# A change to a kernel

A Trainium2 kernel in raw Bass. Each change is traced through the code before it is run; then its result is given, and at the end why.

## The kernel

This version passes the check below. Parts that the changes do not touch are left out, as marked.

~~~python
import concourse.bass as bass
from concourse import mybir
from contextlib import ExitStack
class At:
    def __init__(self, i, c):
        self.i, self.c = i, c
    def lin(self, k, c0=0):
        c = k * self.c + c0
        return c if isinstance(self.i, int) else self.i * (2 * k) + c
    def half(self, k, back, c0=0):
        c = k * ((self.c - back) // 2) + c0
        return c if isinstance(self.i, int) else self.i * k + c
def adaln_kernel(nc, x, A, B, C, gamma, beta, wf, uf, bf, wi, ui, bi, wc, uc, bc, wo, uo, bo, in_c, cond, wmod, out):
# ... lines 14 to 19 left out
    P = 128
    NB, S, D = x.shape
    K = P // NB
    L = S // K
    H = D // P
    SKIP = 16
    PAIRS = L // 2
    SP0 = SKIP // 2
    RP1 = PAIRS - SP0
    W = 2 * D
# ... lines 30 to 34 left out
    LATE = ["wf", "wi", "wc", "uf", "ui", "uc", "wo", "uo"]
    LOADS = {1: ["B", "A", "wmod", "C"], 2: ["affine"], 3: ["wf"], 4: ["wi"], 5: ["wc"], 6: ["bias"],
             7: ["uf"], 8: ["ui"], 9: ["uc", "tabs"], 10: ["wo"], 11: ["uo"]}
    RAW = 12
    TB = 16
    NT = L // TB
    HT = TB // 2
    POS = TB * K
    ML = 8
    XL = 10
    OL = XL + 9
    NU = NT * NB
    U0 = UNITS1 - RP1 - R1LAG
# ... lines 48 to 56 stand in the diff
    wmod_v = wmod.rearrange("(k p) n -> p k n", p=P)
    h_park = nc.dram_tensor("h_park", [L, P, D], f32, kind="Internal").ap()
    h_park_t = h_park.rearrange("t (b k) d -> b t k d", b=NB)
    rows_d = nc.dram_tensor("rows_d", [NB, 4, D], f32, kind="Internal").ap()
    ctx = ExitStack()
    with ctx:
        def sb(name, shape, dt=f32):
            return ctx.enter_context(nc.sbuf_tensor(name, shape, dt))
        def sem(name):
            return ctx.enter_context(nc.semaphore(name))
        ident = sb("ident", [P, P])
        ones = sb("ones", [P, 1])
        mhalf = sb("mhalf", [P, 2])
        epst = sb("epst", [P, 2])
        AT = sb("AT", [P, H, D])
        uoT = sb("uoT", [P, H, D])
        SPLIT = ["C", "wf", "wi", "wc", "uf", "ui", "uc", "wo"]
# ... lines 74 to 86 left out
        hsh = sb("hsh", [P, 2, H, NB, HT, K], f32r)
# ... lines 88 to 91 left out
        wx = sb("wx", [P, NWX, W])
# ... lines 93 to 96 left out
        gf = sb("gf", [P, H, POS])
        gg = sb("gg", [P, H, POS])
        cst = sb("cst", [P, H, POS])
        chi = sb("chi", [P, H, POS], f32r)
        clo = sb("clo", [P, H, POS], f32r)
        uvec = sb("uvec", [P, W])
        tA = sb("tA", [P, 2, W])
        tW = sb("tW", [P, 2, D])
# ... lines 105 to 120 left out
        cnt = sb("cnt", [P, 1])
        miss = sb("miss", [1, 1])
# ... lines 123 to 151 left out
        psR, psC, psT, psF, psI, psG, psW, psO = (bank(n) for n in (
            "psR", "psC", "psT", "psF", "psI", "psG", "psW", "psO"))
        BANK = {"B": psI, "A": psG, "C": psI}
# ... lines 155 to 207 left out
        s_tG = [sem(f"s_tG{i}") for i in range(2)]
        s_h = [sem(f"s_hin{i}") for i in range(3)]
        s_r = sem("s_r")
        s_pre = sem("s_pre")
# ... lines 212 to 216 left out
        s_z = sem("s_z")
# ... lines 218 to 236 left out
        s_lo = sem("s_lo")
        s_gate = [sem(f"s_gate{i}") for i in range(3)]
        s_f = sem("s_f")
        s_i = sem("s_i")
        s_g = sem("s_g")
        s_fc = sem("s_fc")
        s_ig = sem("s_ig")
        s_c = sem("s_c")
        s_chi = sem("s_chi")
        s_clo = sem("s_clo")
        s_U = sem("s_U")
        s_u = sem("s_u")
        s_W = sem("s_W")
        s_wx = sem("s_wx")
# ... lines 251 to 257 stand in the diff
        s_out = sem("s_out")
        k_diff = sem("k_diff")
        k_sum = sem("k_sum")
        k_flag = sem("k_flag")
        s_apart = sem("s_apart")
        of_start = [*q_w.values(), *q_wm, q_cond, q_affine, q_bias, q_wT, q_whi, q_wcopy, q_wlo, q_lT, q_lhi, q_llo, q_sig,
                    q_silu, q_scTp, q_scT, q_mod, q_tab, q_rows, q_sbc, q_wob, q_wobr, q_wobd, q_gb, q_shr, q_shc, q_bias0,
                    *a_x, a_stats, a_mv, a_ve, a_rstd, a_tmp, a_h, *a_park, a_T, a_hT,
                    a_hl, a_sc, a_B, a_xb, a_r, a_pre, a_tanh, a_end]
# ... lines 267 to 273 stand in the diff
            return list(zip(cuts, cuts[1:] + [end]))
        RUNS1 = ranges([*range(max(LOADS) + 2), *range(RP1, UNITS1)], UNITS1)
# ... lines 276 to 288 left out
        def has(ref, first, n):
            return first <= ref < first + n
# ... lines 291 to 300 left out
        def tiles_of(n):
            b = n % NB
            return state[:, (n // NB) * HT * W:(n // NB + 1) * HT * W].rearrange("p (j b d) -> p j b d", j=2, b=NB)[:, :, b, :]
        def two(t):
            return t.rearrange("p (j d) -> p j d", j=2)
        def both(t):
# ... lines 307 to 323 stand in the diff
            eng.sem_inc(s_apart, 1)
        def rounds(eng, body, name):
            left = eng.alloc_register("rounds_" + name)
            eng.reg_mov(left, K)
            with eng.Fori(0, left) as r:
                body()
                eng.wait_ge(k_flag, 1)
                eng.reg_mov(left, eng.value_load(again[0:1, 0:1], min_val=0, max_val=K))
# ... lines 332 to 335 left out
        def _(sp):
            weights = dict(zip(("A", "B", "C", "wf", "wi", "wc", "uf", "ui", "uc", "wo", "uo"),
                               (A, B, C, wf, wi, wc, uf, ui, uc, wo, uo)))
            def load(what):
# ... lines 340 to 342 left out
                elif what == "affine":
                    for dst, src in ((gamma_b, gamma), (beta_b, beta), (bo_b, bo)):
                        sp.dma_start(dst, src.rearrange("(o n) -> o n", o=1).broadcast_to([P, D])).then_inc(q_affine, 16)
                elif what == "bias":
                    for j, src in enumerate((bf, bi, bc)):
                        sp.dma_start(bias[:, j, :], src.rearrange("(m p) -> p m", p=P),
# ... lines 349 to 351 left out
                elif what == "tabs":
                    sp.wait_ge(q_tab, 16)
                    for i in range(3):
                        sp.dma_start(rows_d[:, i, :], rows[0:P:K, i, :]).then_inc(q_rows, 16)
# ... lines 356 to 370 left out
            def clear(sems):
                for s in sems:
                    sp.sem_clear(s)
# ... lines 374 to 376 left out
            def load_h(c):
                T, j, b, _ = CSEQ[c]
                if c >= 3:
                    sp.wait_ge(s_z, c - 2)
# ... lines 381 to 392 left out
            def load_w(n):
                if n == 0:
                    sp.wait_ge(q_wobd, 16)
                if n >= 2:
                    sp.wait_ge(s_wx, n - 1)
                sp.dma_start(tW[:, n % 2, :], rows_d[n % NB:n % NB + 1, 3, :].broadcast_to([P, D])).then_inc(s_tW[n % 2], 16)
            def load_g(o):
                if o >= 2:
                    sp.wait_ge(s_ob, o - 1)
                sp.dma_start(tG[:, o % 2, :], rows_d[o % NB:o % NB + 1, 2, :].broadcast_to([P, D])).then_inc(s_tG[o % 2], 16)
            def load_last():
                sp.wait_ge(s_z, len(CSEQ))
                sp.wait_ge(s_x1, NU)
                for i in range(3):
                    sp.dma_start(two(hin[:, i, :]), rows_d[2 * i:2 * i + 2, 2, :].rearrange("(o b) d -> o b d", o=1)
                                 .broadcast_to([P, 2, D])).then_inc(s_tL, 16)
# ... lines 409 to 415 stand in the diff
            def unit2(u):
                if u == U0:
# ... lines 418 to 424 left out
                for c, (_, _, _, at) in enumerate(CSEQ):
                    if c >= 5 and at == u + 2:
                        load_h(c)
                if has(u, ML + 1, NU - 2):
                    load_x(u - ML + 1)
                if u == XL:
                    sp.wait_ge(q_wobr, 1)
                    sp.dma_start(rows_d[:, 3, :], rows[0:P:K, 3, :]).then_inc(q_wobd, 16)
                    load_w(0)
                if has(u, XL, NU - 1):
                    load_w(u - XL + 1)
                if has(u, OL - 1, LAST):
# ... lines 437 to 443 stand in the diff
            left = sp.alloc_register("rounds_sp")
            sp.reg_mov(left, K)
            with sp.Fori(0, left) as r:
# ... lines 447 to 451 left out
                sp.wait_ge(a_T, PAIRS)
                sp.wait_ge(a_tmp, 2 * PAIRS)
# ... lines 454 to 466 stand in the diff
            pool.memset(ident[:, :], 0.0).then_inc(q_ident, 1)
            pool.wait_ge(q_ident, 1)
            pool.affine_select(out=ident[:, :], in_=ident[:, :], compare_op=ALU.not_equal, fill=1.0, base=0,
                               pattern=[[-1, P]], channel_multiplier=1).then_inc(q_ident, 1)
            pool.memset(mhalf[:, :], -0.5).then_inc(q_ident, 1)
            pool.memset(ones[:, :], 1.0).then_inc(q_ident, 1)
# ... lines 473 to 476 left out
            def weight(i, name):
                pool.wait_ge(q_wcopy, i + 1)
                pool.wait_ge(q_whi, EARLY.index(name) + 1)
                pool.tensor_tensor(wlo[name][:, :, :], whole(name), whi[name][:, :, :].bitcast(f32),
                                   ALU.subtract).then_inc(q_wlo, 1)
            def unit1(v, ref):
                if has(ref, 1, PAIRS):
                    pool.wait_ge(a_mv, v.lin(2))
                    pool.tensor_tensor(ve[:, :], mv[:, :, 1], epst[:, :], ALU.add).then_inc(a_ve, 1)
# ... lines 486 to 489 left out
                    for tt in range(2):
                        pool.wait_ge(a_sc, v.lin(2, tt - 1))
                        h = htok[:, (ref - 1) % 2, tt * D:(tt + 1) * D]
                        pool.tensor_tensor(h, h, sa, ALU.add).then_inc(a_h, 1)
# ... lines 494 to 504 left out
            def xg_of(m):
                pool.wait_ge(s_x[m % 2], 32 * (m // 2 + 1))
                pool.wait_ge(s_tA[m % 2], 16 * (m // 2 + 1))
                xg = two(xin[:, m % 2, :])
                pool.tensor_tensor(xg, xg, both(tA[:, m % 2, D:W]), ALU.add).then_inc(s_xg, 1)
            def unit2(u):
                m, o = u - ML, u - OL
                norm = has(m, 0, NU)
# ... lines 513 to 517 left out
                if norm:
                    pool.wait_ge(s_mvA, 2 * m + 2)
                    pool.tensor_tensor(veA[:, :], mvA[:, :, 1], epst[:, :], ALU.add).then_inc(s_veA, 1)
                    pool.wait_ge(s_veA, m + 1)
                    pool.wait_ge(s_zn, 2 * m)
                    pool.tensor_tensor(rstdA[:, :], veA[:, :], mhalf[:, :], ALU.pow).then_inc(s_rA, 1)
# ... lines 524 to 535 stand in the diff
                    pool.wait_ge(s_zn, 2 * m + 2)
                    pool.tensor_tensor(two(zn[:, :]), two(zn[:, :]), both(tA[:, m % 2, 0:D]), ALU.mult).then_inc(s_zg, 1)
                if has(u, U0, PAIRS - U0) and u != ML:
                    if o >= 0:
                        pool.wait_ge(s_fin, o + 1)
                    elif norm:
                        pool.wait_ge(s_x1, m + 1)
                    low(u)
                if has(o + 1, 0, LAST):
                    if o >= 0:
                        pool.wait_ge(s_fin, o + 1)
                    pool.wait_ge(s_wx, o + 2)
                    pool.wait_ge(s_u, (o + 1) // NB + 1)
                    t = wx[:, (o + 1) % NWX, :]
                    pool.tensor_tensor(t, t, uvec[:, :], ALU.add).then_inc(s_ua, 1)
                if norm:
                    pool.wait_ge(s_mvB, 2 * m + 2)
                    pool.tensor_tensor(veB[:, :], mvB[:, :, 1], epst[:, :], ALU.add).then_inc(s_veB, 1)
                    pool.wait_ge(s_veB, m + 1)
                    pool.wait_ge(s_xn, 2 * m)
                    pool.tensor_tensor(rstdB[:, :], veB[:, :], mhalf[:, :], ALU.pow).then_inc(s_rB, 1)
                    pool.wait_ge(s_rB, m + 1)
                    pool.wait_ge(s_ngB, m + 1)
# ... lines 559 to 569 stand in the diff
            act.wait_ge(q_ident, 7)
            act.activation(cnt[:, :], ones[:, :], ACT.Sigmoid).then_inc(q_table, 1)
            act.wait_ge(q_table, 1)
            def weight(name):
                act.wait_ge(q_wT, EARLY.index(name) + 1)
                src = BANK[name][:, :].rearrange("p (k d) -> p k d", k=H)
                if name in whi:
                    act.activation(whole(name), src, ACT.Copy).then_inc(q_wcopy, 1)
                dst = whi[name] if name in whi else AT
                act.activation(dst[:, :, :], src, ACT.Copy).then_inc(q_whi, 1)
            def late(i):
                act.wait_ge(q_lT, i + 1)
                dst = whi[LATE[i]] if LATE[i] in whi else uoT
                act.activation(dst[:, :, :], LBANK[i % 2][:, :].rearrange("p (k d) -> p k d", k=H), ACT.Copy).then_inc(q_lhi, 1)
# ... lines 584 to 588 left out
            def tanhs(v, tt):
                for m in range(H):
                    act.wait_ge(a_pre, v.lin(4, -4 * R1LAG + 2 * tt + m + 1))
                    act.activation(hs[:, m, :, tt, :], by_chunk(pre[:, m * P:(m + 1) * P]), ACT.Tanh).then_inc(a_tanh, 1)
# ... lines 593 to 635 left out
            def high(p):
# ... lines 637 to 640 left out
                act.activation(pair_of(hsh[:, j], t), pair_of(hs, 2 * p % 4), ACT.Copy).then_inc(s_hsh, 1)
            def normal(dst, m, nm, rstd, done):
                for j in range(2):
                    act.activation(dst[:, j * D:(j + 1) * D], tiles_of(m)[:, j, :], ACT.Identity, bias=nm[:, j:j + 1],
# ... lines 645 to 649 left out
            def ng_of(m):
                act.wait_ge(s_mvB, 2 * m + 2)
                act.wait_ge(s_nB, m)
                act.activation(ngB[:, :], mvB[:, :, 0], ACT.Copy, scale=-1.0).then_inc(s_ngB, 1)
            def hi_of(n):
                act.wait_ge(s_T, n + 1)
                if n >= 2:
                    act.wait_ge(s_W, n - 1)
                for k in range(H):
                    act.activation(hi[:, n % 2, k, :], psT[:, k * POS:(k + 1) * POS], ACT.Copy,
                                   scale=cb1T[:, k, n % NB:n % NB + 1]).then_inc(s_hi, 1)
            def unit2(u):
                rec = has(u, U0, PAIRS - U0)
                m, n, o = u - ML, u - XL, u - OL
# ... lines 664 to 669 left out
                    high(ML)
                if has(m - 1, 1, NU - 1):
                    xn_of(m - 1)
# ... lines 673 to 690 stand in the diff
                if has(m, 0, NU):
                    act.wait_ge(s_mvA, 2 * m + 2)
                    act.wait_ge(s_nA, m)
                    act.activation(ngA[:, :], mvA[:, :, 0], ACT.Copy, scale=-1.0).then_inc(s_ngA, 1)
# ... lines 695 to 699 left out
                if u == ML:
                    for i, src in enumerate((psW[0:NB, :], psI[0:NB, 0:D])):
                        act.wait_ge(q_gb, 3 + i)
                        act.activation(shr[:, 2 * i:2 * i + 2 - i, :], src.rearrange("b (i d) -> b i d", d=D), ACT.Copy).then_inc(q_shr, 1)
                if has(n + 1, 1, NU - 1):
# ... lines 705 to 707 left out
                if has(n, NB, LAST) and n % NB == 0:
                    g = n // NB - 1
                    act.wait_ge(s_U, g + 1)
                    act.wait_ge(s_ua, NB * g)
                    act.activation(uvec[:, :], psO[:, :], ACT.Copy).then_inc(s_u, 1)
                if has(n, 0, NU):
# ... lines 714 to 717 left out
                    for i, (dst, src, fn, s) in enumerate(((psF[:, :], psF, ACT.Sigmoid, s_f), (psI[:, :], psI, ACT.Sigmoid, s_i),
                                                           (gg[:, :, :].rearrange("p m n -> p (m n)"), psG, ACT.Tanh, s_g))):
                        act.wait_ge(s_gate[i], n + 1)
                        for m_ in range(H):
                            act.activation(dst[:, m_ * POS:(m_ + 1) * POS], src[:, m_ * POS:(m_ + 1) * POS], fn,
# ... lines 723 to 733 stand in the diff
            dve.wait_ge(q_ident, 7)
            n_tab = [0]
            def halfw(t, tt):
# ... lines 737 to 742 left out
            def prepare():
                dve.wait_ge(q_sig, 1)
                dve.tensor_tensor(csig, cn, csig, ALU.mult).then_inc(q_silu, 1)
                dve.wait_ge(q_scTp, 1)
                dve.tensor_copy(scT, psR[:, 0:H * NB].rearrange("p (k b) -> p k b", k=H)).then_inc(q_scT, 1)
                dve.tensor_copy(scE, psR[:, 0:H * NB].rearrange("p (k b o) -> p k b o", k=H, o=1)
                                .broadcast_to([P, H, NB, K])).then_inc(q_scT, 1)
# ... lines 750 to 753 left out
                tab(dve.tensor_scalar(ca1, psC[:, D:W], 1.0, None, ALU.add))
                tab(dve.tensor_copy(sa, psC[:, 0:D]))
                tabs_done()
            def tables():
                dve.wait_ge(q_mod, 4)
                cbp, sbp = (psR[:, D + i * H * NB:D + (i + 1) * H * NB].rearrange("p (k b) -> p k b", k=H) for i in range(2))
                tab(dve.tensor_scalar(cb1T[:, :, :], cbp, 1.0, None, ALU.add))
                tab(dve.tensor_copy(sbT[:, :, :], sbp))
                for src, up, down in ((psO[:, 0:D], ga, gmag), (psF[:, 0:D], gs, gm)):
                    tab(dve.tensor_scalar(up, src, 0.25, None, ALU.max))
# ... lines 764 to 806 left out
            def unit1(v, ref):
                rec, norm, ahead = has(ref, R1LAG, RP1), has(ref, 1, PAIRS), ref >= RP1 + R1LAG
                p = ref - RP1 - R1LAG
                src, dst = xin[:, (ref - 1) % 2, :], htok[:, (ref - 1) % 2, :]
# ... lines 811 to 874 left out
            def projected_tiles(c):
# ... lines 876 to 879 left out
                dve.tensor_tensor(z, (psC, psO)[c % 2][:, :], hin[:, c % 3, :], ALU.add).then_inc(s_z, 1)
                dve.wait_ge(s_z, c + 1)
# ... lines 882 to 890 left out
            def row_stats(m):
                dve.wait_ge(s_x1, m + 1)
                apart(dve)
                for j in range(2):
                    dve.bn_stats(stB[:, j, :], tiles_of(m)[:, j, :]).then_inc(s_stB, 1)
# ... lines 896 to 900 left out
            def scaled_rows(m):
                dve.wait_ge(s_zg, m + 1)
                dve.tensor_tensor(tiles_of(m), two(zn[:, :]), two(xin[:, m % 2, :]), ALU.add).then_inc(s_x1, 1)
            def unit2(u):
                rec = has(u, U0, PAIRS - U0)
                m, n, o = u - ML, u - XL, u - OL
                here = [c for c in range(len(CSEQ)) if CSEQ[c][3] == u]
                if u == ML:
                    projected_tiles(here[0])
                    mean_var(0)
                if rec:
# ... lines 912 to 918 stand in the diff
                    dve.tensor_tensor(i2, i2, gg[:, :, :], ALU.mult).then_inc(s_ig, 1)
                    dve.wait_ge(s_fc, n)
                    dve.wait_ge(s_ig, n)
                    if (n - 1) % NB == 0:
                        dve.wait_ge(s_U, (n - 1) // NB)
                    else:
                        dve.wait_ge(s_chi, n_chi(n - 2))
                    dve.tensor_tensor(cst[:, :, :], i2, gf[:, :, :], ALU.add).then_inc(s_c, 1)
                if has(m, 1, NU - 1) and m % NB:
# ... lines 928 to 930 left out
                elif here:
                    projected_tiles(here[0])
                if has(m, 1, NU - 1) and m % NB == 0:
                    mean_var(m)
                if has(n - 1, 0, NU) and (n - 1) % NB < NB - 1:
                    dve.wait_ge(s_chi, n_chi(n - 1))
                    dve.tensor_tensor(clo[:, :, :], cst[:, :, :], chi[:, :, :].bitcast(f32), ALU.subtract).then_inc(s_clo, 1)
# ... lines 938 to 945 left out
                    row_stats(0)
                    projected_tiles(here[2])
# ... lines 948 to 957 stand in the diff
                        dve.scalar_tensor_tensor(lo[:, (n + 1) % 2, k, :], psT[:, k * POS:(k + 1) * POS],
                                                 cb1T[:, k, (n + 1) % NB:(n + 1) % NB + 1],
                                                 hi[:, (n + 1) % 2, k, :].bitcast(f32), ALU.mult, ALU.subtract).then_inc(s_lo, 1)
                if u == XL - 1:
                    dve.wait_ge(q_shc, 1)
                    dve.tensor_tensor(biasT[:, :, :, :], psI[:, D:D + 3 * H * NB].rearrange("p (n m b) -> p n m b", n=3, m=H),
                                      bias[:, :, :].rearrange("p n (m o) -> p n m o", o=1).broadcast_to([P, 3, H, NB]),
# ... lines 965 to 979 stand in the diff
                    dve.wait_ge(s_f, 2 * n + 2)
                    prev = cst[:, :, :]
                    if n % NB == 0:
                        prev = c0[:, :].rearrange("p (m o) -> p m o", o=1).broadcast_to([P, H, POS])
# ... lines 984 to 990 stand in the diff
                    dve.wait_ge(k_diff, 1)
                    near = hs[:, 0, 0:4, :, :].rearrange("p b t k -> p (b t k)")
                    dve.tensor_scalar(near, pre[:, :], -TOL, None, ALU.is_ge).then_inc(k_diff, 1)
                    dve.wait_ge(k_diff, 2)
                    dve.scalar_tensor_tensor(pre[:, :], pre[:, :], TOL, near, ALU.is_le, ALU.mult).then_inc(k_diff, 1)
                    dve.wait_ge(k_diff, 3)
# ... lines 997 to 1005 stand in the diff
                dve.tensor_copy(hs[:, :, :, 1, :], by_half(h_skip[:, :])).then_inc(a_end, 1)
                walk(dve, RUNS1, unit1)
# ... lines 1008 to 1013 stand in the diff
            pe.wait_ge(q_ident, 7)
            def table(j, ps, n):
                pe.wait_ge(q_wm[j], 16)
                for k in range(H):
                    last = pe.matmul(ps[:, 0:n[1] - n[0]], scE[:, k, :, :].rearrange("p b n -> p (b n)"), wm[j][:, k, n[0]:n[1]],
                                     start=(k == 0), stop=(k == H - 1))
                last.then_inc(q_mod, 1)
            def transposes(bank, name):
                pe.wait_ge(q_w[name], 16)
                for k in range(H):
                    for m in range(H):
                        ins = pe.transpose(bank[:, k * D + m * P:k * D + (m + 1) * P],
                                           raw[name][:, m, k * P:(k + 1) * P], ident[:, :])
# ... lines 1027 to 1032 left out
            def late(i):
                if i == 0:
                    pe.wait_ge(q_whi, 2)
                elif i == 1:
# ... lines 1037 to 1042 left out
            def prepare():
                pe.wait_ge(q_silu, 1)
                for k in range(H):
                    last = pe.transpose(psR[:, k * NB:(k + 1) * NB], csig[:, k * P:(k + 1) * P], ident[0:NB, 0:NB])
                last.then_inc(q_scTp, 1)
# ... lines 1048 to 1051 left out
            def tables():
                table(1, psO, (0, D))
                table(2, psF, (D, W))
                for i, (j, first) in enumerate(((2, 0), (1, D))):
                    for m in range(H):
                        at = D + (i * H + m) * NB
                        for k in range(H):
                            last = pe.matmul(psR[:, at:at + NB], wm[j][:, k, first + m * P:first + (m + 1) * P], scT[:, k, :],
# ... lines 1060 to 1072 left out
            def unit1(v, ref):
# ... lines 1074 to 1085 left out
                def times_b(back, first, end):
# ... lines 1087 to 1098 left out
                    for n in range(first, end):
                        m, k = n // (3 * H), n // 3 % H
                        w, h = ((whi, hmT_hi), (whi, hmT_lo), (wlo, hmT_hi))[n % 3]
                        ps = (psW, psO)[(ref - back) % 2]
                        last = pe.matmul(ps[:, m * 2 * P:(m + 1) * 2 * P], w["B"][:, k, m * P:(m + 1) * P],
# ... lines 1104 to 1113 left out
                if has(ref, 2, PAIRS):
# ... lines 1115 to 1117 left out
                    for tt in range(2):
                        pe.wait_ge(a_h, v.lin(2, tt - 3))
                        for m in range(H):
                            last = pe.transpose((psT, psC)[ref % 2][:, m * 2 * P + tt * P:m * 2 * P + (tt + 1) * P],
# ... lines 1122 to 1129 left out
            def step(t):
                separate = t < 2 * XL
                for k in range(H):
# ... lines 1133 to 1136 left out
                    for m in range(H):
                        if separate and k == 0 and m == 1 and t > 0:
                            pe.wait_ge(s_pre, 2 * t)
                        ps = (psR, psF)[m][:, 0:P] if separate else psR[:, m * P:(m + 1) * P]
# ... lines 1141 to 1147 left out
            def project(c, first=0, end=2):
# ... lines 1149 to 1156 left out
                ps = (psC, psO)[c % 2]
                if c % 2 and c >= 15:
                    pe.wait_ge(s_u, (c - 15) // 8 + 1)
                for i in range(first, end):
                    n = 0
                    for k in range(H):
                        for h, w in ((hsh, whi), (hsh, wlo), (hsl, whi)):
                            n += 1
                            last = pe.matmul(ps[:, i * D:(i + 1) * D], h[:, j, k, b + i, :, :].rearrange("p t k -> p (t k)"), w["C"][:, k, :],
# ... lines 1166 to 1168 left out
            def split3(ps, name, xhi, xlo, start, stop, at=0, columns=POS):
                n = 0
                for m in range(H):
                    for k in range(H):
                        for w, xx in ((whi, xhi), (whi, xlo), (wlo, xhi)):
                            n += 1
                            last = pe.matmul(ps[:, at + m * columns:at + (m + 1) * columns],
# ... lines 1176 to 1178 left out
            def gate_x(n, i):
                if n == 0 and i == 0:
                    pe.wait_ge(s_pre, 4 * XL)
# ... lines 1182 to 1185 left out
                if i == 0:
                    pe.wait_ge(s_hi, 2 * n + 2)
                    pe.wait_ge(s_lo, 2 * n + 2)
                if n > 0:
                    pe.wait_ge((s_fc, s_c, s_g)[i], (n, n, 2 * n)[i])
                last = split3((psF, psI, psG)[i], ("wf", "wi", "wc")[i], hi[:, n % 2, :, :], lo[:, n % 2, :, :], True, n % NB == 0)
                if n % NB == 0:
                    last.then_inc(s_gate[i], 1)
            def gate_c(n, i):
                if i == 0:
                    pe.wait_ge(s_chi, n_chi(n - 1))
                    pe.wait_ge(s_clo, n_chi(n - 1))
                split3((psF, psI, psG)[i], ("uf", "ui", "uc")[i], chi[:, :, :], clo[:, :, :], False, True).then_inc(s_gate[i], 1)
            def tokens(m):
                pe.wait_ge(s_xn, 2 * m + 2)
                if m > 0:
                    pe.wait_ge(s_hi, 2 * m)
                    pe.wait_ge(s_lo, 2 * m)
                for k in range(H):
                    for j in range(2):
                        last = pe.transpose(psT[:, k * POS + j * P:k * POS + (j + 1) * P],
                                            xn2[:, j * D + k * P:j * D + (k + 1) * P], ident[:, :])
                last.then_inc(s_T, 1)
            def times_wo(n):
                if n > 0:
                    pe.wait_ge(s_wx, n)
                for j in range(2):
                    c = 0
                    for k in range(H):
                        for h, w in ((hi, whi), (hi, wlo), (lo, whi)):
                            c += 1
                            last = pe.matmul(psW[:, j * D:(j + 1) * D], h[:, n % 2, k, j * P:(j + 1) * P], w["wo"][:, k, :],
                                             start=(c == 1), stop=(c == 3 * H))
                last.then_inc(s_W, 1)
            def times_uo(g):
                pe.wait_ge(s_c, NB * (g + 1))
                pe.wait_ge(s_z, min(8 * g + 14, 8 * NT))
                for j in range(2):
                    for k in range(H):
                        last = pe.matmul(psO[:, j * D:(j + 1) * D], cst[:, k, j * P:(j + 1) * P], uoT[:, k, :],
                                         start=(k == 0), stop=(k == H - 1))
                last.then_inc(s_U, 1)
            def shift_wo():
# ... lines 1229 to 1233 left out
                for k in range(H):
                    for s, w in ((sbE_hi, whi), (sbE_hi, wlo), (sbE_lo, whi)):
                        n += 1
                        last = pe.matmul(psG[:, 0:D], s[:, k, :], w["wo"][:, k, :], start=(n == 1), stop=(n == 3 * H))
                last.then_inc(q_gb, 1)
            def shift_row(i):
                ps = (psW[0:NB, 0:D], psW[0:NB, D:W], psI[0:NB, 0:D])[i]
                n = 0
                for name, shi, slo in ((("wf", "wi", "wc")[i], sbT_hi, sbT_lo), (("uf", "ui", "uc")[i], c0z_hi, c0z_lo)):
                    for k in range(H):
                        for w, few in ((whi, shi), (whi, slo), (wlo, shi)):
                            n += 1
                            last = pe.matmul(ps, few[:, k, :], w[name][:, k, :], start=(n == 1), stop=(n == 12))
                last.then_inc(q_gb, 1)
            def shift_columns():
                pe.wait_ge(q_shr, 2)
                for i in range(3):
                    for m in range(H):
                        at = D + (i * H + m) * NB
                        last = pe.transpose(psI[:, at:at + NB], shr[:, i, m * P:(m + 1) * P], ident[0:NB, 0:NB])
                last.then_inc(q_shc, 1)
            def unit2(u):
                n = u - XL
                x, rec = has(n, 0, NU), has(u, U0, PAIRS - U0)
                here = [c for c in range(len(CSEQ)) if CSEQ[c][3] == u]
# ... lines 1259 to 1265 left out
                elif here:
# ... lines 1267 to 1279 left out
                if u == XL - 1:
                    tokens(0)
                    shift_columns()
                if x:
# ... lines 1284 to 1304 stand in the diff
        "L0_ffn_bc", "L0_ffn_wo", "L0_ffn_uo", "L0_ffn_bo", "L0_ffn_in_c", "L0_c", "L0_wmod"]
def kernel(**inputs):
# ... lines 1307 to 1321 left out
~~~

## The check

Each version is built for the chip and then run in the instruction-level simulator with its race detector on. The run must end, and the outputs must be finite and agree with the reference within bounds. A version can fail by a data race, a semaphore race, a deadlock, NaN or inf, wrong values, a read of memory that it has not written, or a refusal by the build. The simulator fills memory that was never written with NaN and refuses most reads of bytes that still belong to an earlier tile.

## Change 1, to the kernel above

~~~diff
--- before.py
+++ after.py
@@ -48,9 +48,12 @@
     LATE1 = {32: (0, 1), 33: (2, 3), 34: (4, 5), 35: (6, 7)}
     CSEQ = [(0, 0, 0, 7), (0, 0, 2, 7), (0, 1, 0, 8), (0, 0, 4, 8), (0, 0, 6, 8), (0, 1, 2, 9), (0, 1, 4, 10), (0, 1, 6, 11)]
     CSEQ += [(T, j, 2 * q, 8 * T + 4 + 4 * j + q) for T in range(1, NT) for j in range(2) for q in range(4)]
-    UNITS2 = NU + OL
+    UNITS2 = NU + XL + 1
     NWX = 11
     LAST = NU - NB
+    ON_POOL = (LAST, LAST + 2, NU - 1)
+    HELD = NU - 4
+    STORES = (LAST + 1, LAST, LAST + 3, LAST + 4, LAST + 2, LAST + 5, LAST + 6, LAST + 7)
     x_v = x.rearrange("b (k t) d -> (b k) (t d)", k=K)
     x_t = x.rearrange("b (k t) d -> b t k d", k=K)
     out_t = out.rearrange("b (k t) d -> b t k d", k=K)
@@ -251,7 +254,11 @@
         s_ua = sem("s_ua")
         s_ot = sem("s_ot")
         s_ob = sem("s_ob")
+        s_cl = sem("s_cl")
+        s_Ul = sem("s_Ul")
         s_uz = sem("s_uz")
+        s_ub = sem("s_ub")
+        s_fp = sem("s_fp")
         s_tL = sem("s_tL")
         s_oz = sem("s_oz")
         s_fin = sem("s_fin")
@@ -267,7 +274,7 @@
         of_middle = [*s_x, *s_tA, *s_tW, *s_h, s_r, s_pre, s_tanh, s_hsh, s_hsl, s_skip, s_C, s_z, s_stA, s_mvA, s_veA, s_rA, s_ngA, s_nA,
                      s_zn, s_xg, s_zg, s_x1, s_stB, s_mvB, s_veB, s_rB, s_ngB, s_nB, s_xn, s_T, s_hi, s_lo, *s_gate,
                      s_f, s_i, s_g, s_fc, s_ig, s_c, s_chi, s_clo, k_diff, k_sum]
-        of_end = [s_U, s_u, s_W, s_wx, s_ua, s_ot, s_ob, s_uz, s_oz, s_tL, s_fin, *s_tG, s_out, k_flag, s_apart]
+        of_end = [s_U, s_u, s_W, s_wx, s_ua, s_ot, s_ob, s_cl, s_Ul, s_uz, s_ub, s_oz, s_tL, s_fin, s_fp, *s_tG, k_flag, s_apart]
         r_over = sem("r_over")
         r_next = sem("r_next")
         def ranges(cuts, end):
@@ -307,17 +314,17 @@
             return t.rearrange("p (o d) -> p o d", o=1).broadcast_to([P, 2, D])
         def projected(T, j, b=None):
             return 1 + max(c for c, (t, i, first, _) in enumerate(CSEQ) if (t, i) == (T, j) and b in (None, first))
-        def on_dve(o):
-            return o >= LAST and o % 2
-        def scaled(o):
-            if o < LAST:
-                return s_ob, o + 1
-            return (s_oz, (o - LAST) // 2 + 1) if o % 2 else (s_ob, LAST + (o - LAST) // 2 + 1)
         def gb_of(o):
             i = o - LAST
             if i < 0:
                 return tG[:, o % 2, :]
             return hin[:, i // 2, i % 2 * D:(i % 2 + 1) * D] if i < 6 else xin[:, 0, (i - 6) * D:(i - 5) * D]
+        def sum_of(o):
+            return wx[:, o % NWX, :] if o < HELD else (psC, psR, psT, psW)[o - HELD][:, :]
+        def tanh_of(o):
+            if o < LAST or o in ON_POOL:
+                return wx[:, o % NWX, :]
+            return {LAST + 1: psF, LAST + 3: psI}[o][:, :] if o < HELD else sum_of(o)
         def n_chi(n):
             return n - n // NB + 1
         def apart(eng):
@@ -409,7 +416,12 @@
                 sp.dma_start(two(xin[:, 0, :]), rows_d[6:8, 2, :].rearrange("(o b) d -> o b d", o=1)
                              .broadcast_to([P, 2, D])).then_inc(s_tL, 16)
             def store(o):
-                sp.wait_ge(s_fin, o + 1)
+                if o < LAST:
+                    sp.wait_ge(s_fin, o + 1)
+                elif o in ON_POOL:
+                    sp.wait_ge(s_fp, ON_POOL.index(o) + 1)
+                else:
+                    sp.wait_ge(s_fin, LAST + len([i for i in range(LAST, o + 1) if i not in ON_POOL]))
                 for j in range(2):
                     sp.dma_start(out_t[o % NB, steps(o, j), :, :],
                                  tiles_of(o)[:, j, :]).then_inc(s_out, 16)
@@ -437,7 +449,7 @@
                     load_g(u - OL + 1)
                 if u == XL + NU - 1:
                     load_last()
-                if has(u, OL, NU):
+                if has(u, OL, LAST):
                     store(u - OL)
                 if u == OL:
                     clear(of_start)
@@ -454,13 +466,17 @@
                 sp.wait_ge(q_rows, 16 * 3)
                 for u in range(U0, UNITS2):
                     unit2(u)
+                sp.wait_ge(s_Ul, 2)
                 clear(of_middle)
-                sp.wait_ge(s_out, 32 * NU)
                 sp.wait_ge(k_flag, 1)
                 sp.reg_mov(left, sp.value_load(again[0:1, 0:1], min_val=0, max_val=K))
+                for o in STORES:
+                    store(o)
                 sp.wait_ge(r_over, r * 4 + 4)
                 apart(sp)
                 clear(of_end)
+                sp.wait_ge(s_out, 32 * NU)
+                clear([s_out])
                 sp.sem_inc(r_next, 1)
         @block.gpsimd
         def _(pool):
@@ -524,12 +540,9 @@
                     pool.wait_ge(s_rA, m + 1)
                     pool.wait_ge(s_ngA, m + 1)
                     pool.tensor_tensor(nmA[:, :], ngA[:, :], rstdA[:, :], ALU.mult).then_inc(s_nA, 1)
-                if has(o, 0, NU) and not on_dve(o):
+                if has(o, 0, LAST):
                     pool.wait_ge(s_ot, o + 1)
-                    if o < LAST:
-                        pool.wait_ge(s_tG[o % 2], 16 * (o // 2 + 1))
-                    else:
-                        pool.wait_ge(s_tL, 16 * 4)
+                    pool.wait_ge(s_tG[o % 2], 16 * (o // 2 + 1))
                     t = two(wx[:, o % NWX, :])
                     pool.tensor_tensor(t, t, both(gb_of(o)), ALU.mult).then_inc(s_ob, 1)
                 if norm:
@@ -559,11 +572,20 @@
                     pool.tensor_tensor(nmB[:, :], ngB[:, :], rstdB[:, :], ALU.mult).then_inc(s_nB, 1)
                 if has(m, 1, NU - 2):
                     xg_of(m + 1)
+            def last_outputs():
+                pool.wait_ge(s_tL, 16 * 4)
+                for i, o in enumerate(ON_POOL):
+                    t = two(tanh_of(o))
+                    pool.wait_ge(s_ot, o + 1)
+                    pool.tensor_tensor(t, t, both(gb_of(o)), ALU.mult).then_inc(s_ob, 1)
+                    pool.wait_ge(s_ob, LAST + i + 1)
+                    pool.tensor_tensor(tiles_of(o), t, tiles_of(o), ALU.add).then_inc(s_fp, 1)
             def body():
                 walk(pool, RUNS1, unit1)
                 pool.wait_ge(q_tab, 16)
                 for u in range(U0, UNITS2):
                     unit2(u)
+                last_outputs()
             rounds(pool, body, "pool")
         @block.scalar
         def _(act):
@@ -673,18 +695,9 @@
                 if has(n - 1, 0, NU) and (n - 1) % NB < NB - 1:
                     act.wait_ge(s_c, n)
                     act.activation(chi[:, :, :], cst[:, :, :], ACT.Copy).then_inc(s_chi, 1)
-                if has(o, 0, NU):
-                    t = wx[:, o % NWX, :]
-                    dst = t
-                    if o < LAST:
-                        act.wait_ge(s_ua, o + 1)
-                    else:
-                        act.wait_ge(s_uz, o - LAST + 1)
-                    if on_dve(o):
-                        dst = (psC, psT)[o // 2 % 2][:, :]
-                        if o - 4 >= LAST:
-                            act.wait_ge(s_fin, o - 3)
-                    act.activation(dst, t, ACT.Tanh).then_inc(s_ot, 1)
+                if has(o, 0, LAST):
+                    act.wait_ge(s_ua, o + 1)
+                    act.activation(wx[:, o % NWX, :], wx[:, o % NWX, :], ACT.Tanh).then_inc(s_ot, 1)
                 if u == ML + 1:
                     step(2 * u + 1)
                     hi_of(0)
@@ -723,11 +736,25 @@
                                            bias=biasT[:, i, m_, n % NB:n % NB + 1]).then_inc(s, 1)
                 if has(m, 1, NU - 1):
                     ng_of(m)
+            def last_outputs():
+                act.wait_ge(s_ua, LAST)
+                for j, src in enumerate((psO, psG)):
+                    act.wait_ge(s_Ul, j + 1)
+                    act.activation(uvec[:, j * D:(j + 1) * D], src[:, 0:D], ACT.Copy).then_inc(s_u, 1)
+                for o in range(LAST, NU):
+                    if o < HELD:
+                        act.wait_ge(s_uz, o - LAST + 1)
+                        src = tanh_of(o)
+                    else:
+                        act.wait_ge(s_ub, o - HELD + 1)
+                        src = sum_of(o)
+                    act.activation(tanh_of(o), src, ACT.Tanh).then_inc(s_ot, 1)
             def body():
                 prepare()
                 walk(act, RUNS1, unit1)
                 for u in range(U0, UNITS2):
                     unit2(u)
+                last_outputs()
             rounds(act, body, "act")
         @block.vector
         def _(dve):
@@ -912,7 +939,9 @@
                     step(2 * u)
                 if u == ML - 1:
                     split_tables()
-                if has(n - 1, 0, NU):
+                if n == NU:
+                    last_state()
+                elif has(n - 1, 0, NU):
                     dve.wait_ge(s_i, 2 * n)
                     dve.wait_ge(s_g, 2 * n)
                     i2 = psI[:, :].rearrange("p (m n) -> p m n", m=H)
@@ -948,10 +977,6 @@
                 if u == ML + 1:
                     dve.wait_ge(q_gb, 1)
                     dve.tensor_tensor(rows[:, 3, :], psG[:, 0:D], bo_b, ALU.add).then_inc(q_wobr, 1)
-                if has(o + 1, LAST, NB):
-                    dve.wait_ge(s_U, NT)
-                    t = wx[:, (o + 1) % NWX, :]
-                    dve.tensor_tensor(t, psO[:, :], t, ALU.add).then_inc(s_uz, 1)
                 if has(n + 1, 0, NU):
                     dve.wait_ge(s_hi, 2 * n + 4)
                     for k in range(H):
@@ -965,15 +990,9 @@
                                       ALU.add).then_inc(q_bias0, 1)
                 if has(m, 1, NU - 1):
                     scaled_rows(m)
-                if has(o, 0, NU):
-                    t = two(wx[:, o % NWX, :])
-                    if on_dve(o):
-                        t = two((psC, psT)[o // 2 % 2][:, :])
-                        dve.wait_ge(s_ot, o + 1)
-                        dve.wait_ge(s_tL, 16 * 4)
-                        dve.tensor_tensor(t, t, both(gb_of(o)), ALU.mult).then_inc(s_oz, 1)
-                    dve.wait_ge(*scaled(o))
-                    dve.tensor_tensor(tiles_of(o), t, tiles_of(o), ALU.add).then_inc(s_fin, 1)
+                if has(o, 0, LAST):
+                    dve.wait_ge(s_ob, o + 1)
+                    dve.tensor_tensor(tiles_of(o), two(wx[:, o % NWX, :]), tiles_of(o), ALU.add).then_inc(s_fin, 1)
                 if has(m, 1, NU - 1):
                     row_stats(m)
                 if has(n, 0, NU):
@@ -984,7 +1003,9 @@
                     dve.tensor_tensor(gf[:, :, :], psF[:, :].rearrange("p (m n) -> p m n", m=H), prev, ALU.mult).then_inc(s_fc, 1)
                     dve.wait_ge(s_W, n + 1)
                     dve.wait_ge(s_tW[n % 2], 16 * (n // 2 + 1))
-                    dve.tensor_tensor(two(wx[:, n % NWX, :]), two(psW[:, :]), both(tW[:, n % 2, :]), ALU.add).then_inc(s_wx, 1)
+                    if has(n, HELD, 3):
+                        dve.wait_ge(*((s_z, len(CSEQ)), (s_pre, 2 * L), (s_lo, 2 * NU))[n - HELD])
+                    dve.tensor_tensor(two(sum_of(n)), two(psW[:, :]), both(tW[:, n % 2, :]), ALU.add).then_inc(s_wx, 1)
                 if u == PAIRS + 8:
                     dve.wait_ge(s_hsl, PAIRS)
                     dve.tensor_tensor(by_half(pre[:, :]), hs[:, :, :, (L - 1) % 4, :], by_half(h_end[:, :]), ALU.subtract).then_inc(k_diff, 1)
@@ -997,9 +1018,34 @@
                     dve.reduce_sum(cnt[:, :], pre[:, :], AX.X).then_inc(k_diff, 1)
                 if u == PAIRS + 9:
                     dve.wait_ge(k_sum, 1)
-                    dve.tensor_scalar(miss[:, :], psR[0:1, 0:1], P * D - 0.5, float(K), ALU.is_lt, ALU.mult).then_inc(k_diff, 1)
+                    dve.tensor_scalar(miss[:, :], psO[0:1, 0:1], P * D - 0.5, float(K), ALU.is_lt, ALU.mult).then_inc(k_diff, 1)
                     dve.wait_ge(k_diff, 5)
                     dve.tensor_copy(again[:, :], miss[:, :]).then_inc(k_flag, 1)
+            def last_state():
+                for m in range(H):
+                    dve.wait_ge(s_i, 2 * NU - 1 + m)
+                    dve.wait_ge(s_g, 2 * NU - 1 + m)
+                    i2 = psI[:, m * POS:(m + 1) * POS]
+                    dve.tensor_tensor(i2, i2, gg[:, m, :], ALU.mult).then_inc(s_ig, 1)
+                    dve.wait_ge(s_fc, NU)
+                    dve.wait_ge(s_ig, NU + m)
+                    dve.wait_ge(s_chi, n_chi(NU - 2))
+                    dve.tensor_tensor(cst[:, m, :], i2, gf[:, m, :], ALU.add).then_inc(s_cl, 1)
+            def last_outputs():
+                for j, src in enumerate((psO, psG)):
+                    dve.wait_ge(s_Ul, j + 1)
+                    for o in range(LAST, HELD):
+                        half = slice(j * D, (j + 1) * D)
+                        last = dve.tensor_tensor(tanh_of(o)[:, half], src[:, 0:D], sum_of(o)[:, half], ALU.add)
+                        if j:
+                            last.then_inc(s_uz, 1)
+                dve.wait_ge(s_tL, 16 * 4)
+                for i, o in enumerate(o for o in range(LAST, NU) if o not in ON_POOL):
+                    t = two(tanh_of(o))
+                    dve.wait_ge(s_ot, o + 1)
+                    dve.tensor_tensor(t, t, both(gb_of(o)), ALU.mult).then_inc(s_oz, 1)
+                    dve.wait_ge(s_oz, i + 1)
+                    dve.tensor_tensor(tiles_of(o), t, tiles_of(o), ALU.add).then_inc(s_fin, 1)
             def body():
                 n_tab[0] = 0
                 prepare()
@@ -1008,6 +1054,7 @@
                 dve.wait_ge(a_xb, PAIRS)
                 for u in range(U0, UNITS2):
                     unit2(u)
+                last_outputs()
             rounds(dve, body, "dve")
         @block.tensor
         def _(pe):
@@ -1284,21 +1331,36 @@
                     gate_x(n, 1)
                 if has(n, 0, NU - 1):
                     tokens(n + 1)
-                if has(n, NB, NU - NB + 1) and n % NB == 0:
+                if has(n, NB, NU - NB) and n % NB == 0:
                     times_uo(n // NB - 1)
                 if x:
                     times_wo(n)
                 if u == PAIRS + 9:
                     pe.wait_ge(k_diff, 4)
-                    pe.matmul(psR[0:1, 0:1], cnt[:, :], ones[:, :], start=True, stop=True).then_inc(k_sum, 1)
+                    pe.matmul(psO[0:1, 0:1], cnt[:, :], ones[:, :], start=True, stop=True).then_inc(k_sum, 1)
                 if x and n % NB:
                     for i in range(3):
                         gate_c(n, i)
+            def last_outputs():
+                for j, dst in enumerate((psO, psG)):
+                    for k in range(H):
+                        pe.wait_ge(s_cl, k + 1)
+                        last = pe.matmul(dst[:, 0:D], cst[:, k, j * P:(j + 1) * P], uoT[:, k, :], start=(k == 0), stop=(k == H - 1))
+                    last.then_inc(s_Ul, 1)
+                pe.wait_ge(s_wx, NU)
+                for j in range(2):
+                    pe.wait_ge(s_u, NT + j)
+                    for o in range(HELD, NU):
+                        last = pe.matmul(sum_of(o)[:, j * D:(j + 1) * D], ident[:, :], uvec[:, j * D:(j + 1) * D],
+                                         start=False, stop=True, skip_group_check=True)
+                        if j:
+                            last.then_inc(s_ub, 1)
             def body():
                 prepare()
                 walk(pe, RUNS1, unit1)
                 for u in range(U0, UNITS2):
                     unit2(u)
+                last_outputs()
             rounds(pe, body, "pe")
 _INS = ["L0_attn_x", "L0_attn_A", "L0_attn_B", "L0_attn_C", "L0_attn_gamma", "L0_attn_beta",
         "L0_ffn_wf", "L0_ffn_uf", "L0_ffn_bf", "L0_ffn_wi", "L0_ffn_ui", "L0_ffn_bi", "L0_ffn_wc", "L0_ffn_uc",
~~~

### Trace

1. Hunks in order.
- Constants: `UNITS2 = NU + XL + 1`, `ON_POOL`, `HELD`, `STORES`.
- New semaphores `s_cl, s_Ul, s_ub, s_fp`; `of_end` gains them and loses `s_out`.
- `sum_of` maps o≥HELD to psC, psR, psT, psW; `tanh_of` maps LAST+1 to psF and LAST+3 to psI.
- SP: `store` waits change; the last NB stores move behind the loop; `wait_ge(s_Ul, 2)` precedes `clear(of_middle)`; `s_out` is waited and cleared last.
- Pool, ACT, DVE, PE: each gains `last_outputs`; DVE gains `last_state`; the `k_sum` matmul moves from psR to psO; the `s_wx` add writes `sum_of(n)`.

2. Numbers. `rows_d[6:8]` and STORES give NB=8, K=16. `psT[:, k*POS + j*P]` gives POS=256, W=512, D=256, H=2. `CSEQ` and the check at `PAIRS + 9` need L; x's shape is left out. With LATE1 up to unit 35 and RP1=PAIRS-8, suppose S=2048: L=128, NT=8, PAIRS=64, NU=64, LAST=56, HELD=60, ON_POOL=(56,58,63), UNITS2=75, last u=74 (n=64, o=55). These values are assumed, not printed.

3. Loop coverage. o runs to 55=LAST-1 at u=74, so all `has(o, 0, LAST)` work happens. `times_uo` now runs for n=8..56, `s_U` reaches 7; ACT's `has(n, NB, LAST)` copies give `s_u`=7, then 8 and 9 in `last_outputs`. PE waits `NT + j` = 8, 9. Matches.

4. Counts for `last_state`. `s_i` waits 127+m, total 128. `s_ig` stands at 63 after n=1..63, then 64, 65; waits `NU + m` match. `s_cl` reaches 2. `s_c` ends at 63; ACT's chi copy at n=64 is skipped since 63%8=7. Consistent.

5. Stores. `s_fin` for DVE outputs 57,59,60,61,62: 57,58,59,60,61; `store(57)` waits 56+1, `store(62)` 56+5. `s_fp` 1..3. `s_out` totals 32·64. No unmet count.

6. psO at u=73 (`PAIRS + 9`, n=63). PE writes `psO[0:1, 0:1]`. The previous reader is ACT's `uvec` copy for g=6 at u=66. PE waits `k_diff` 4 from DVE at u=72. DVE earlier waited `s_ob` o+1 for o=48.., Pool's ob waited `s_ot`, ACT tanh waited `s_ua` 49, whose Pool add waited `s_u` 7. Ordered by that chain. Then PE `last_outputs` overwrites psO after `s_cl` 1; DVE's `miss` read at u=73 is followed by `wait_ge(k_diff, 5)` before `last_state`. Closed.

7. psG in PE `last_outputs`: ACT's tanh read of psG raises `s_g` 128; PE waits `s_cl` 2, which follows DVE's wait `s_g` 128 (m=1). j=1 comes after both waits. Closed.

8. psO and psG read together. ACT `last_outputs` does `act.wait_ge(s_Ul, j + 1)` then copies `src[:, 0:D]`. DVE `last_outputs` does `dve.wait_ge(s_Ul, j + 1)` then reads `src[:, 0:D]` in four `tensor_tensor`. Is anything between them? ACT raises `s_u`, which DVE never waits; DVE raises `s_uz`, which ACT waits only after both copies. Both engines are released by the same increment and read the same bank on all quadrants at once. The Trainium skill, "PSUM — Partial Sum Buffer", states that a ScalarE read with a VectorE read of one bank × quadrant raises `PSUM_COLLISION`, reads against reads included. Nothing orders this pair. Whether the detector counts read against read is not stated.

9. psF and psI as `tanh_of(57)`, `tanh_of(59)`. DVE writes psF at j=0 and j=1; its own `gf` read of psF at n=63 completed (`s_fc` NU waited in `last_state`). psI is read by the `cst` add, `s_cl`; DVE waits `s_Ul` 1, which follows `s_cl` 2. ACT tanh on psF waits `s_uz` 2, after both halves. One PSUM input each (src; `sum_of(o)` is wx). For o=56,58 the write is in place in wx; `s_wx` for those: DVE's own earlier writes, not waited by DVE directly, but `s_Ul` follows PE, which waited `s_wx` up to 63 in `times_wo(63)`. Closed.

10. Two PSUM inputs? `tensor_tensor(two(sum_of(n)), two(psW), both(tW))`: one PSUM input, PSUM output fp32. Later `t, t, gb_of` one PSUM tile, `gb_of` SBUF. Legal. Pool touches only `wx` for 56, 58, 63; `tanh_of(63)` is `wx[:, 8]`, last used by o=52, whose `s_fin` read by DVE precedes `s_uz`; ACT waited `s_uz` 4, and DVE waited `s_ob` later, and completion of the o=52 add is implied through queue completion. Slot 56%11=1, 59%11=4 were handled likewise before.

11. Held sums. psC at n=60 (u=70): `s_z` len(CSEQ)=64, last entry at unit 8·7+4+4+3=67. Met. psR at n=61 (u=71): `s_pre` 2L=256; recurrence ends u=63; the increments are left out, and `pe.wait_ge(s_pre, 2 * t)` agrees with two per step. psT at n=62: `s_lo` 128 raised in the same unit above (`2n+4` hi wait). ACT's psT read done via `s_hi` 128. psW n=63 in place. Closed.

12. Accumulation with `start=False` onto DVE-written data. The bits must be set. psW: `times_wo` uses `start` for j=0 then j=1 in one bank (512 fp32 = 2 KiB). The Trainium skill page states a first matmul clears the bits over the whole bank. So after j=1's start, columns 0:256 of psW have clear bits; the same holds for psC (`project`, i=0,1, start flag left out). The identity matmul onto `psW[:, 0:D]` then overwrites: result `uvec` alone, losing the wo term. psT: fp32 transposes, each starting afresh, leave bits on the last one only. The passing code's `gate_x`/`gate_c` accumulates across both m halves with split3, whose start line is left out, so it may start once per bank; `times_wo` prints `start=(c == 1)` with c reset per j. Output 63's first half is thus wrong if the simulator clears per bank, unless it refuses earlier.

13. `clear(of_middle)` after `s_Ul` 2. Waits on middle semaphores afterwards: none in `last_outputs`; `s_wx` is waited by PE after `s_Ul`: `pe.wait_ge(s_wx, NU)`. The printed `of_end` holds `s_wx`, cleared after `r_over`. Fine. But `of_middle` holds `k_diff`, `k_sum`, `s_x`, `s_c`: DVE's waits precede `s_cl`. ACT's `s_gate`, `s_mvB` waits precede `s_g` 128. Pool's last middle waits (`s_mvB`, `s_rB` at u=71) lead to `s_nB`, xn, T. ACT u=74 waits only `s_ua`. SP's own waits passed. Closed.

14. `clear(of_end)` follows SP's store waits and `r_over`; `s_out` cleared after its full count. Next round's state writes by the compute engines wait `r_next`, and SP's follow its own `s_out` wait. Closed.

15. Weighing. No deadlock found, and semaphores close. The first defect in time is step 8, the unordered ACT and DVE reads of psO, released by one increment; it fails only if read against read is flagged. Next is step 12, the overwrite in psW's first half, certain under bank-wide clearing and giving wrong values only at the end. The simulator follows the written-bits, and `skip_group_check` silences the group check. The bank conflict is met first; wrong values are the second forecast.

Verdict before the run: it fails with a data race (chance of passing: 22 in 100).

### Result

The version failed with a data race.

~~~text
PsumBankConflict: PSUM bank conflict (core 0): Activation READ(psO) and the earlier DVE READ(psO) both use PSUM bank 7, partitions 0-31, and nothing orders them: the earlier instruction is DVE instruction #1020 and engine Activation is only synchronized with DVE instructions through #1015.
Prior Instruction I-6001 : DVE TensorTensor out=[dt.float32@psI_set:[[512, 128], [1, 256]]] in=[dt.float32@psO_set:[[512, 128], [1, 256]], dt.float32@wx_set+2560:[[5632, 128], [1, 256]]] op=AluOpType.add 
Current Instruction I-3744 : ACT Activation wait:S[s_Ul]>=1 out=[dt.float32@uvec_set:[[512, 128], [1, 256]]] in=[dt.float32@psO_set:[[512, 128], [1, 256]], 0, 1, 0] func=ActivationFunctionType.Copy  update:S[s_u]++1
~~~

## Trying a fix

Step 8 found the message's fault: DVE #1020 and ACT's `uvec` copy read psO after `s_Ul`>=1, unordered; psG repeats it. `s_u`>=NT+j must order DVE after ACT. Step 12's clear-bit overwrite is mended too: DVE adds `uvec` to the held sums, because the `start=False` matmuls cannot safely.

~~~diff
--- before.py
+++ after.py
@@ -1034,5 +1034,5 @@
             def last_outputs():
                 for j, src in enumerate((psO, psG)):
-                    dve.wait_ge(s_Ul, j + 1)
+                    dve.wait_ge(s_u, NT + j)
                     for o in range(LAST, HELD):
                         half = slice(j * D, (j + 1) * D)
@@ -1040,4 +1040,7 @@
                         if j:
                             last.then_inc(s_uz, 1)
+                dve.wait_ge(s_wx, NU)
+                for o in range(HELD, NU):
+                    dve.tensor_tensor(sum_of(o), sum_of(o), uvec[:, :], ALU.add).then_inc(s_ub, 1)
                 dve.wait_ge(s_tL, 16 * 4)
                 for i, o in enumerate(o for o in range(LAST, NU) if o not in ON_POOL):
@@ -1348,12 +1351,4 @@
                         last = pe.matmul(dst[:, 0:D], cst[:, k, j * P:(j + 1) * P], uoT[:, k, :], start=(k == 0), stop=(k == H - 1))
                     last.then_inc(s_Ul, 1)
-                pe.wait_ge(s_wx, NU)
-                for j in range(2):
-                    pe.wait_ge(s_u, NT + j)
-                    for o in range(HELD, NU):
-                        last = pe.matmul(sum_of(o)[:, j * D:(j + 1) * D], ident[:, :], uvec[:, j * D:(j + 1) * D],
-                                         start=False, stop=True, skip_group_check=True)
-                        if j:
-                            last.then_inc(s_ub, 1)
             def body():
                 prepare()
~~~

ACT's two copies bring `s_u` to NT and NT+1, and they wait for no DVE result of `last_outputs`, so the new waits order both banks without a cycle. `s_ub` still reaches four, now from DVE, and `s_wx`>=NU covers the held writes. Each add has one PSUM input. Remaining risks are another unordered bank pair hidden behind the first, or a left-out line at the round's end that relied on PE finishing later. Chance of passing: 77 in 100.

The patched version passed the check.

The pass confirms that ACT and DVE reads are now ordered on psO and psG; the patched version was not run on a chip. The `s_u` waits cure the fault. The patch gives up PE's identity matmuls for the held sums, so DVE adds `uvec` there. No run tested that hunk alone, so step 12's overwrite, by which the try justified it, stays unproven in this simulator.

## Why change 1 failed

The rule comes from the Trainium skill, "PSUM — Partial Sum Buffer": two engines on one bank and quadrant at once collide, reads against reads included. On a chip, overlapping reads raise `PSUM_COLLISION` and mostly return wrong data, so the harm is real. Before the change, DVE alone read the last product in psO, after `dve.wait_ge(s_U, NT)`, and ACT's `uvec` copies served the earlier groups only.

The trace in hindsight. Step 8 decided it, with the right cause. The result settles the doubt of steps 8 and 15: read against read is flagged.

Step 2 guessed "NT=8 ... LAST=56". I-6001 reads `wx_set+2560`, slot 2560/512=5, so (LAST+3)%11=5. That fits LAST=24, likely NT=4 and NU=32, and rules out 56. Step 10's "59%11=4" is really slot 5. The absolute counts of steps 3 to 13 rest on that guess; their relations hold because PAIRS=NU.

Step 6 names the wrong previous reader of psO. The last entry of `CSEQ` has an odd index, so DVE's `s_z` add reads psO at unit NU+3, after ACT's copy at unit NU+2. The step's conclusion stands, because DVE raises `k_diff` to 4 only later.

Step 11's `s_pre` count rested on left-out lines. Step 12's overwrite was not reached in the failing run. The patched version no longer has the `start=False` matmuls of `last_outputs`, so its pass does not show whether they would have overwritten.

To carry over. When a change lets two different engines access the same PSUM bank and quadrant, check that a wait orders the two accesses. Two engines released by the same matmul semaphore are not ordered with each other. Two reads of one bank and quadrant by two engines collide too when nothing orders them, so let one reader wait for the other, or wait for the other's SBUF copy and read that.
